# A change to a kernel

A Trainium2 kernel in raw Bass. Each change is traced through the code before it is run; then its result is given, and at the end why.

## The inputs

From the reference program:

~~~python
kernel_name = 'mk_perceiver_d2_seqx_r4_c86b9d'
~~~

The reference program's inputs, by name, type and shape:

~~~text
x: float32 [32, 64, 256]
ctx_768: float32 [32, 256, 192]
mask_BxS2_bk0: bool [32, 256]
L0_xattn_W_q: float32 [256, 512]
L0_xattn_W_k: float32 [192, 512]
L0_xattn_W_v: float32 [192, 512]
L0_xattn_W_o: float32 [512, 256]
L0_xattn_b_o: float32 [256]
L0_attn_wq: float32 [256, 256]
L0_attn_wk_a: float32 [64, 256]
L0_attn_wk_b: float32 [256, 64]
L0_attn_wv_a: float32 [64, 256]
L0_attn_wv_b: float32 [256, 64]
L0_attn_wo: float32 [256, 256]
L0_ffn_weight: float32 [256, 256]
L0_ffn_ln_gamma: float32 [256]
L0_ffn_ln_beta: float32 [256]
L1_xattn_Wq: float32 [256, 256]
L1_xattn_bq: float32 [256]
L1_xattn_Wk: float32 [256, 192]
L1_xattn_bk: float32 [256]
L1_xattn_Wv: float32 [256, 192]
L1_xattn_bv: float32 [256]
L1_xattn_Wo: float32 [256, 256]
L1_xattn_bo: float32 [256]
L1_attn_ln_scale: float32 [256]
L1_attn_ln_bias: float32 [256]
L1_attn_W_hidden: float32 [256, 1024]
L1_attn_b_hidden: float32 [1024]
L1_attn_W_qk: float32 [256, 128]
L1_attn_b_qk: float32 [128]
L1_attn_os_weight: float32 [2, 128]
L1_attn_os_bias: float32 [2, 128]
L1_attn_W_out: float32 [512, 256]
L1_attn_b_out: float32 [256]
L1_ffn_router_w: float32 [160, 256]
L1_ffn_expert_bias: float32 [160]
L1_ffn_w_gate: float32 [160, 128, 256]
L1_ffn_w_down: float32 [160, 256, 128]
L1_ffn_w_gate_shared: float32 [128, 256]
L1_ffn_w_down_shared: float32 [256, 128]
~~~

## The kernel

This version passes the check below. Parts that the changes do not touch are left out, as marked.

~~~python
from contextlib import ExitStack
from math import sqrt
import numpy as np
import concourse.bass as bass
from concourse import mybir
F32 = mybir.dt.float32
I32 = mybir.dt.int32
U32 = mybir.dt.uint32
U8 = mybir.dt.uint8
ALU = mybir.AluOpType
ACT = mybir.ActivationFunctionType
AX = mybir.AxisListType
P = 128
BATCHES, SEQ, DIM = 32, 64, 256
CTX, CDIM = 256, 192
TILES = BATCHES * SEQ // P
H0, D0 = 8, 64
H1, D1 = 16, 16
TOKENS = BATCHES * SEQ
EXPERTS, TOPK, INTER = 160, 8, 128
BLOCKS = -(-((TOKENS * TOPK + EXPERTS * (P - 1)) // P) // 4) * 4
ROWS = BLOCKS * P
PAIRS = TOKENS * TOPK
PAGES = (PAIRS + EXPERTS * (P - 1)) // P
EARLY = 8
PAGE_BITS = 16
WIDE = 272
NEG = -3.4028234663852886e38
class Chain:
    def __init__(self, nc, ctx, eng, name):
        self.eng, self.sem, self.n = eng, ctx.enter_context(nc.semaphore(name)), 0
    def link(self, ins):
        self.n += 1
        ins.then_inc(self.sem, 1)
        self.eng.wait_ge(self.sem, self.n)
    def reset(self):
        if self.n:
            self.eng.sem_clear(self.sem)
        self.n = 0
# ... lines 40 to 53 left out
def bc(ap, axis, n):
    shape = list(ap.shape)
    shape[axis] = n
    return ap.broadcast_to(shape)
def phase2_weights(a, sb):
    loads = []
    def const(dst, src):
        loads.append((dst, src))
    def weights(name, rows, cols, p=P):
        w = sb(name, [p, rows // p, cols])
        const(w[:, :, :], a[name].rearrange("(c p) n -> p c n", p=p))
        return w
    def spread(name, n):
        w = sb(name, [P, n])
        const(w[:, :], bc(a[name].rearrange("(a n) -> a n", a=1), 0, P))
        return w
    def column(name, n):
        w = sb(name, [P, n])
        const(w[:, :], a[name])
        return w
    wf = weights("wf", DIM, DIM)
    wqd, wod = weights("wqd", DIM, DIM), weights("wod", DIM, DIM)
    wka, wkb = weights("wka2", P, DIM), weights("wkb2", P, DIM)
# ... lines 77 to 97 left out
    def __init__(self, nc, sem, name, plan):
        self.name, self.plan = name, plan
        self.sem = {e: sem(f"{name}_{e}") for e in ("pe", "dve", "act", "pool")}
        self.per, self.at = plan.get(name, ({e: 0 for e in self.sem}, {}))
        self.n, self.seen = {}, {}
    def done(self, i, e, ins, event):
        n = self.n.setdefault(i, {k: 0 for k in self.sem})
        n[e] += 1
        assert self.at.get(event, (e, n[e])) == (e, n[e]) and not any(v[e] for k, v in self.n.items() if k > i), (self.name, event, i)
        self.seen[event] = (e, n[e])
        self.plan[self.name] = (n, self.seen)
        ins.then_inc(self.sem[e], 1)
    def wait(self, eng, events, i):
        if i >= 0:
            e, k = max(self.at.get(event, ("pe", 1)) for event in ([events] if isinstance(events, str) else events))
            eng.wait_ge(self.sem[e], i * self.per[e] + k)
def weave(parts):
    due = []
    for start, part in parts:
        due.append([start + next(part), len(due), start, part])
    while due:
        due.sort()
        first = due[0]
        at = next(first[3], None)
        if at is None:
            due.remove(first)
        else:
            first[0] = max(first[0], first[2] + at)
def later_keys(nc, a, G, D, bank, cT, kT, vv, weights, s_ctx):
    pe, act, sp = nc.tensor, nc.scalar, nc.sync
    wka, wkb, wva, wvb, bkd = weights
    def keys_values(i, banks_free=None):
        z = i % 2
        yield -6.24
        G.wait(sp, "v3", i - 2)
        sp.dma_start(cT[z][:, :, :], a["ctx2"][i]).then_inc(s_ctx[z], 16)
        yield 8.64
        pe.wait_ge(s_ctx[z], (i // 2 + 1) * 16)
        if i == 0:
            banks_free()
        for m in range(2):
            D.wait(pe, f"e{4 + m}", i - 1)
            pe.matmul(bank[m][:, :], wka[:, 0, m * P:(m + 1) * P], cT[z][:, 0, :], start=True, stop=False)
        yield 13.06
        for m in range(2):
            r = slice(64 * m, 64 * m + 64)
            G.done(i, "pe", pe.matmul(bank[m][:, :], wkb[r, 0, m * P:(m + 1) * P], cT[z][r, 1, :], start=False, stop=True), f"k{m}")
        for m in range(2):
            yield (1.78, 15.72)[m]
            G.wait(act, f"k{m}", i)
            D.wait(act, "s1", i - 2)
            G.done(i, "act", act.activation(kT[z][:, m, :], bank[m][:, :], ACT.Identity, bias=bkd[:, m:m + 1]), f"k{m}e")
        yield -239.21
        for m in range(2):
            D.wait(pe, f"e{6 + m}", i - 1)
        for t in range(2):
            yield (-151.75, 20.80)[t]
            cols = slice(t * DIM, (t + 1) * DIM)
            for m in range(2):
                q = 2 * m + t
                pe.matmul(bank[2 + m][:, cols], cT[z][:, 0, q * P:(q + 1) * P], wva[:, 0, :], start=True, stop=False)
            for m in range(2):
                q, r = 2 * m + t, slice(64 * m, 64 * m + 64)
                G.done(i, "pe", pe.matmul(bank[2 + m][:, cols], cT[z][r, 1, q * P:(q + 1) * P], wvb[r, 0, :], start=False, stop=True), f"v{q}")
        for m in range(2):
            yield (21.90, -289.55)[m]
            G.wait(act, f"v{2 * m + 1}", i)
            D.wait(act, "pv", i - 2)
            G.done(i, "act", act.copy(vv[z][:, 2 * m:2 * m + 2, :], bank[2 + m][:, :].rearrange("p (c n) -> p c n", c=2)), f"v{m}e")
    return keys_values
def phase2(nc, a, turns, keys_values, routes, rings, sem, bank, X, XN, ident, small, dchain, pool_waits, resident, kT, vv, qs, qb, bg2, sc):
# ... lines 169 to 172 left out
    with ph:
        def sb(name, shape, dt=F32):
            return ph.enter_context(nc.sbuf_tensor(name, shape, dt))
        def pair(name, shape, dt=F32):
            return [sb(f"{name}{z}", shape, dt) for z in range(2)]
# ... lines 178 to 213 left out
        before = pair("before", [P, EXPERTS])
# ... lines 215 to 237 left out
        pe.wait_ge(s_max, 2)
        pe.matmul(bank[7][:, 0:1], ones[0:1, 0, :], sc[0:1, 3:4], start=True, stop=True).then_inc(s_max, 1)
        dve.wait_ge(s_max, 3)
        link(dve.tensor_copy(sc[:, 2:3], bank[7][:, 0:1]))
# ... lines 242 to 250 left out
        C, D, E, F, R, G = turns
        V, W, Y = (Count(nc, sem, n) for n in ("common_turn", "common_up", "common_down"))
        def halves(b):
            return b[:, 0:2 * P].rearrange("p (c n) -> p c n", c=2)
        def mean_var(S, i, st, x, name, scale=1.0, shift=1e-5):
            link(dve.bn_stats(st[:, 0:6], x))
            link(dve.bn_aggr(st[:, 6:8], st[:, 0:6]))
            S.done(i, "dve", dve.tensor_scalar(st[:, 8:9], st[:, 7:8], scale, shift, ALU.mult, ALU.add), name)
        def power(st):
            return pool.tensor_tensor(st[:, 9:10], st[:, 8:9], small[:, 0:1], ALU.pow)
# ... lines 261 to 564 left out
        def grow(j):
            R.wait(pool, "spot", j)
            R.wait(pool, "ids", j - 1)
            pool.tensor_scalar(grown[:, 0, :], need[:, :], float(P), None, ALU.mult)
            step(pool.tensor_tensor(grown[:, 1, :], need[:, :], fresh[:, 1, :], ALU.mult))
            pool.tensor_tensor(room[:, :], room[:, :], grown[:, 0, :], ALU.add)
            pool.tensor_tensor(lift[:, :], lift[:, :], grown[:, 0, :], ALU.add)
            R.done(j, "pool", pool.tensor_tensor(origin[:, :], origin[:, :], grown[:, 1, :], ALU.add), "grown")
        def stage_f(j):
# ... lines 574 to 643 left out
            for k in range(TOPK):
                yield (47.60, -147.38, -265.62, -402.66, -929.45, -425.55, -194.73, -197.20)[k]
                R.wait(pool, "ids", j)
                pool.indirect_dma_start(out=xs_d, out_offset=bass.IndirectOffsetOnAxis(ap=slot_id[z][:, k:k + 1], axis=0),
                                        in_=xw[z][:, k, :], in_offset=None, bounds_check=last_row, oob_is_err=False).then_inc(s_rows[z], 16)
            if j == TILES - 1:
                grow(j)
        def first_weights():
            yield -20.90
            sp.wait_ge(s_rows[0], 16 * TOPK)
            with nc.allow_non_contiguous_dma(reason="one word of each page"):
                sp.dma_start(todo_row[0:1, 0:EARLY], page_words(xs_d)[0:1, 0:EARLY, :].rearrange("p q o -> p (q o)")).then_inc(s_todo, 16)
            sp.wait_ge(s_todo, 16)
            D.wait(sp, "pv", TILES - 1)
            for r in range(EARLY):
                load_weights(sp, a, todo_row, r, w[r], s_w[r])
        def common_in():
            for n in range(TILES // 2):
                yield 1.60 * n
                if n == 0:
                    D.wait(sp, [f"pT{u}" for u in range(8)], TILES - 1)
                V.wait(sp, "pe", n - 3)
                for z in range(2):
                    sp.wait_ge(s_xf[z], (n + 1) * 16)
                sp.dma_start(ex[:, 5 + n % 3, :].rearrange("p (g n) -> p g n", g=2), xf_d.rearrange("(q g p) n -> q p g n", g=2, p=P)[n]).then_inc(s_common[n % 3], 16)
# ... lines 669 to 682 left out
        def common_up():
            for n in range(TILES // 2):
                yield 2.20 * n
                V.wait(pe, "act", n)
                W.wait(pe, "act", n - 2)
                for c in range(2):
                    last = pe.matmul(bank[2 + n % 2][:, 0:DIM], wgs[:, c, :], ex[:, n % 2, c * DIM:(c + 1) * DIM], start=(c == 0), stop=(c == 1))
                W.done("pe", last)
                W.wait(act, "pe", n)
                Y.wait(act, "pe", n - 2)
                W.done("act", act.activation(ex[:, 4, n % 2 * DIM:n % 2 * DIM + DIM], bank[2 + n % 2][:, 0:DIM], ACT.Silu))
        def common_down():
            for n in range(TILES // 2):
                yield 2.20 * n
                if n == 0:
                    D.wait(pe, "norm", TILES - 1)
                    E.wait(pe, ("x4", "x5"), TILES - 1)
                W.wait(pe, "act", n)
                Y.wait(pe, "dve", n - 3)
                for z in range(2):
                    at = n % 2 * DIM + z * P
                    last = pe.matmul(bank[4 + n % 3][:, z * DIM:(z + 1) * DIM], ex[:, 4, at:at + P], wds[:, 0, :], start=True, stop=True)
                Y.done("pe", last)
        def common_out():
            for n in range(TILES // 2):
                yield 2.20 * n
                Y.wait(dve, "pe", n)
                Y.done("dve", dve.tensor_tensor(X[:, 2 * n:2 * n + 2, :], bank[4 + n % 3][:, :].rearrange("p (g n) -> p g n", g=2), X[:, 2 * n:2 * n + 2, :], ALU.add))
# ... lines 711 to 722 left out
    def __init__(self, nc, sem, name):
        self.sem = {e: sem(f"{name}_{e}") for e in ("pe", "dve", "act")}
    def done(self, e, ins):
        ins.then_inc(self.sem[e], 1)
    def wait(self, eng, e, b):
        if b >= 0:
            eng.wait_ge(self.sem[e], b + 1)
def page_words(xs_d):
    return xs_d.rearrange("(q p) w -> p q w", p=P)[:, :, DIM + 1:DIM + 2]
def load_weights(sp, a, todo_row, q, dst, s_w):
    e = sp.value_load(todo_row[0:1, q:q + 1].bitcast(U32))
    sp.dma_start(dst, a["wexp"][bass.ds(e, 1)].rearrange("a p n -> (a p) n"), bounds_check="skip_entire_dma").then_inc(s_w, 16)
def experts(nc, a, sem, bank, ident, todo_row, xs_d, y_d, X, tops, rates, spots, wts, spare, rings, dchain, out):
    pe, dve, act, pool, sp = nc.tensor, nc.vector, nc.scalar, nc.gpsimd, nc.sync
    DEEP = 8
    UP, DOWN, AHEAD, STRIDE, WEIGHED = 2, 4, 6, 87, 12
    DOUBLES = 16
    ex, pT, xw, slot_id, w, xgT, h, s_rows, s_todo, s_w = rings
    ph = ExitStack()
    with ph:
        xg = ph.enter_context(nc.sbuf_tensor("xg", [P, DOUBLES, 2, WIDE], F32))
        y = ph.enter_context(nc.sbuf_tensor("y", [P, DEEP, DIM], F32))
        zw = ph.enter_context(nc.sbuf_tensor("zw", [P, TILES, TOPK], F32))
        total = ph.enter_context(nc.sbuf_tensor("total", [P, 4, TILES], F32))
        junk = ph.enter_context(nc.sbuf_tensor("junk", [P, 2, EXPERTS], F32))
# ... lines 748 to 753 left out
        T, U, D = (Count(nc, sem, n) for n in ("turn", "up", "down"))
# ... lines 755 to 759 left out
        def load(b):
            z = b % DEEP
            D.wait(sp, "pe", b - DEEP)
            load_weights(sp, a, todo_row, 2 * steps[b // 2] + b % 2, w[z], s_w[z])
        def load_rows(d):
            gone = d - DOUBLES
            if gone >= 0:
                T.wait(act, "pe", 2 * gone + 1)
                b = 2 * gone + 1
                act.wait_ge(s_y[b % DEEP], (b // DEEP + 1) * 16)
            act.dma_start(xg[:, d % DOUBLES, :, :], doubles[steps[d]]).then_inc(s_g[d % DOUBLES], 16)
        def turn(b):
            z, bk = b % DEEP, bank[b % 4]
            d = b // 2
            pe.wait_ge(s_g[d % DOUBLES], (d // DOUBLES + 1) * 16)
            T.wait(pe, "dve", b - 4)
            for c in range(2):
                last = pe.transpose(bk[:, c * P:(c + 1) * P], xg[:, d % DOUBLES, b % 2, c * P:(c + 1) * P], ident[:, :])
            T.done("pe", last)
            T.wait(dve, "pe", b)
            U.wait(dve, "pe", b - DEEP)
            T.done("dve", dve.tensor_copy(xgT[z][:, :, :], bk[:, 0:2 * P].rearrange("p (c n) -> p c n", c=2)))
        def up(b):
            z, bk = b % DEEP, bank[4 + b % 2]
            pe.wait_ge(s_w[z], (b // DEEP + 1) * 16)
            T.wait(pe, "dve", b)
            U.wait(pe, "act", b - 2)
            for c in range(2):
                last = pe.matmul(bk[:, 0:P], w[z][:, c * P:(c + 1) * P], xgT[z][:, c, :], start=(c == 0), stop=(c == 1))
            U.done("pe", last)
            U.wait(act, "pe", b)
            D.wait(act, "pe", b - DEEP)
            U.done("act", act.activation(h[z][:, :], bk[:, 0:P], ACT.Silu))
        def down(b):
# ... lines 794 to 803 left out
            pool.indirect_dma_start(out=y_d, out_offset=bass.IndirectOffsetOnAxis(ap=who, axis=0), in_=y[:, z, :],
                                    in_offset=None, bounds_check=last_pair, oob_is_err=False).then_inc(s_y[z], 16)
        def weigh(b):
            t, k = divmod(b, WEIGHED)
# ... lines 808 to 824 left out
        def spread(n):
            if n == 0:
                act.wait_ge(s_wts, 1)
            t, k = diags[n // TOPK], n % TOPK
            act.activation(diag[n], ident[:, :], ACT.Copy, scale=wts[:, t, k:k + 1]).then_inc(s_diag, 1)
# ... lines 830 to 853 left out
        RING = len(g)
# ... lines 855 to 875 left out
        for t in diags:
# ... lines 877 to 881 left out
            for k in range(TOPK):
                last = pe.matmul(bk[:, 0:DIM], diag[n * TOPK + k], g[t % RING][:, k, :], start=False, stop=(k == TOPK - 1))
            last.then_inc(s_mix, 1)
        pairs = [t for t in range(TILES) if sums[t] == "d"]
        for i in range(0, len(pairs), 2):
            for k in range(TOPK):
                for z in range(2):
                    t = pairs[i + z]
                    if k == 0:
# ... lines 891 to 893 left out
                        prev = X[:, t, :]
                    else:
                        dve.wait_ge(s_sum[z], i // 2 * TOPK + k)
                        prev = y[:, 2 * ((i + z) % 4) + (k - 1) % 2, :]
# ... lines 898 to 900 left out
        for t in range(TILES):
            n = place[t]
            if sums[t] == "p":
                act.wait_ge(s_mix, n + 1)
                act.copy(X[:, t, :], bank[n % 4][:, 0:DIM]).then_inc(s_copy, 1)
                act.wait_ge(s_copy, n + 1)
                act.dma_start(outs[t], X[:, t, :]).then_inc(s_out, 16)
            else:
                act.wait_ge(s_sum[n % 2], (n // 2 + 1) * TOPK)
                act.dma_start(outs[t], y[:, 2 * (n % 4) + (TOPK - 1) % 2, :]).then_inc(s_o[n % 4], 16)
# ... lines 911 to 913 left out
def phase1_weights(a, sb):
    groups = {"k": [], "q": [], "m": [], "v": [], "o": []}
    def load(group, name, shape, dst, src):
        buf = sb(name, shape)
        groups[group].append((dst(buf), src))
        return buf
    whole = lambda w: w[:, :]
    wka = load("k", "wk0a", [P, 512], whole, a["wk0a"])
    wkb = load("k", "wk0b", [P, 512], whole, a["wk0b"])
    wq = load("q", "wq0", [P, 2, 512], lambda w: w[:, :, :], a["wq0"].rearrange("(c p) n -> p c n", p=P))
    bo = load("m", "bo0", [P, DIM], whole, bc(a["bo0"].rearrange("(a n) -> a n", a=1), 0, P))
# ... lines 925 to 932 left out
    groups["o"].append((wraw[:, 0:2, :], a["wqs"].rearrange("(c p) n -> p c n", p=P)))
    groups["o"].append((wraw[0:64, 2, :], a["wkb"]))
    wlb = load("o", "wlb", [P, DIM], lambda w: w[64:128, :], a["wvb"])
    wla = load("o", "wla", [P, 2, P], lambda w: w[:, :, 0:64], a["wka"].rearrange("(c p) n -> p c n", p=P))
    groups["o"].append((wla[:, :, 64:128], a["wva"].rearrange("(c p) n -> p c n", p=P)))
    wos = load("o", "wos", [P, 2, DIM], lambda w: w[:, :, :], a["wos"].rearrange("(c p) n -> p c n", p=P))
    gam = load("o", "gam", [P, DIM], whole, bc(a["gam"].rearrange("(a n) -> a n", a=1), 0, P))
    bet = load("o", "bet", [P, DIM], whole, bc(a["bet"].rearrange("(a n) -> a n", a=1), 0, P))
    rope = load("o", "rope", [P, 2 * P], whole, bc(a["c_rope"], 0, P))
    return (wka, wkb, wq, bo, mk, wva, wvb, wo, wraw, wlb, wla, wos, gam, bet, rope, pTB), groups
def phase1(nc, a, plan, keys_values, sem, bank, X, XN, ident, head, small, dchain, resident, loads, prepared, sc, amaxes, xs_d):
    pe, dve, act, pool, sp = nc.tensor, nc.vector, nc.scalar, nc.gpsimd, nc.sync
    ph = ExitStack()
    with ph:
        def sb(name, shape, dt=F32):
            return ph.enter_context(nc.sbuf_tensor(name, shape, dt))
        def pair(name, shape, dt=F32):
            return [sb(f"{name}{z}", shape, dt) for z in range(2)]
        (wka, wkb, wq, bo, mk, wva, wvb, wo, wraw, wlb, wla, wos, gam, bet, rope, pTB), groups = phase1_weights(a, sb)
        tern, wf, wod = resident[0], resident[1], resident[3]
        bqd, bvd, bod, bg, bqk, cones = (resident[k] for k in (8, 10, 11, 16, 18, 28))
# ... lines 954 to 956 left out
        idle = sb("idle", [1, 2])
        cT = pair("cT1", [P, 2, 512])
        kT, cN = pair("kTA", [P, 4, 512]), pair("cNA", [P, 4, CDIM])
        stA = sb("stA", [P, 16])
        xnA = sb("xnA", [P, DIM])
# ... lines 962 to 967 left out
        pT = sb("pTA", [P, 4, 2, 2, P])
        low, high = pair("mixlow", [P, 2, 256]), pair("mixhigh", [P, 4, 2, 64])
        oT = sb("oTA", [P, 4, P])
        x1 = pair("x1", [P, DIM])
# ... lines 972 to 983 left out
        oTB = sb("oTB", [P, 2, P])
        t3 = sb("t3", [P, 2, DIM])
        s_setup, s_id, s_clear, s_load = sem("s_setup"), sem("s_id"), sem("s_clear"), sem("s_load")
        s_first, s_others = sem("s_first_x"), sem("s_other_x")
# ... lines 988 to 994 left out
        def fetch(queue, group):
            for dst, src in groups[group]:
                queue.dma_start(dst, src).then_inc(s_group[group], 16)
        def fetched(eng, group):
            eng.wait_ge(s_group[group], 16 * len(groups[group]))
# ... lines 1000 to 1007 left out
        for p in range(2):
            pool.memset(high[p][:, :, :, :], 0.0).then_inc(s_setup, 1)
        pool.memset(zeros[:, 0:DIM], 0.0).then_inc(s_setup, 1)
        pool.memset(zeros[:, DIM:DIM + 1].bitcast(U32), PAIRS).then_inc(s_setup, 1)
        pool.memset(zeros[:, DIM + 1:WIDE].bitcast(U32), EXPERTS).then_inc(s_setup, 1)
        for e in (dve, act, pool):
            e.wait_ge(s_setup, 7)
        K, Q, A, B = (Turns(nc, sem, n, plan) for n in ("K", "Q", "A", "B"))
        def mean_var(S, i, st, x, name, scale=1.0, shift=1e-5):
            link(dve.bn_stats(st[:, 0:6], x))
            link(dve.bn_aggr(st[:, 6:8], st[:, 0:6]))
            S.done(i, "dve", dve.tensor_scalar(st[:, 8:9], st[:, 7:8], scale, shift, ALU.mult, ALU.add), name)
        def power(st):
            return pool.tensor_tensor(st[:, 9:10], st[:, 8:9], small[:, 0:1], ALU.pow)
        def keys(i):
            z = i % 2
            yield -287.91
            K.wait(sp, "k3", i - 2)
            sp.dma_start(cT[z][:, :, :], a["ctx2"][i]).then_inc(s_ctx[z], 16)
            A.wait(sp, ("low0", "low1"), i - 2)
            sp.dma_start(cN[z][:, :, :], a["ctxn"][i]).then_inc(s_nat[z], 16)
            if i == 0:
                fetch(sp, "v")
                fetch(sp, "o")
                sp.dma_start(X[:, 1:TILES, :], xs[:, 1:TILES, :]).then_inc(s_others, 16)
            if i == 1:
                for dst, src in loads:
                    sp.dma_start(dst, src).then_inc(s_load, 16)
            for p in range(2):
                yield (8.91, -208.03)[p]
                if p == 0:
                    if i == 0:
                        fetched(pe, "k")
                    pe.wait_ge(s_ctx[z], (i // 2 + 1) * 16)
                for m in (2 * p, 2 * p + 1):
                    A.wait(pe, f"{('low', 'high')[m % 2]}{p}e", i - 1)
                    pe.matmul(bank[m][:, :], wka[:, m * P:(m + 1) * P], cT[z][:, 0, :], start=True, stop=False)
            for p in range(2):
                yield (15.24, -17.35)[p]
                for m in (2 * p, 2 * p + 1):
                    r = slice(64 * (m % 2), 64 * (m % 2) + 64)
                    K.done(i, "pe", pe.matmul(bank[m][:, :], wkb[r, m * P:(m + 1) * P], cT[z][r, 1, :], start=False, stop=True), f"k{m}")
        def keys_out(i):
            z = i % 2
            for m in range(4):
                yield (17.12, -13.34, 20.53, -44.59)[m]
                K.wait(act, f"k{m}", i)
                A.wait(act, "s1", i - 2)
                K.done(i, "act", act.copy(kT[z][:, m, :], bank[m][:, :]), f"k{m}e")
        def queries(i):
            z = i % 2
            yield 9.89
            if i == 0:
                dve.wait_ge(s_first, 16)
                pool.wait_ge(s_first, 16)
            if i == 1:
                dve.wait_ge(s_others, 16)
                pool.wait_ge(s_others, 16)
            mean_var(Q, i, stA, X[:, i, :], "var")
            yield -641.07
            Q.wait(pool, "var", i)
            Q.done(i, "pool", power(stA), "rstd")
            yield -113.64
            Q.wait(dve, "rstd", i)
            Q.wait(dve, "xnT", i - 1)
            Q.done(i, "dve", dve.tensor_scalar(xnA[:, :], X[:, i, :], stA[:, 6:7], stA[:, 9:10], ALU.subtract, ALU.mult), "xn")
            yield -560.85
            if i == 0:
                fetched(pool, "m")
                fetched(dve, "m")
            A.wait(pool, "x1", i - 2)
            Q.done(i, "pool", pool.tensor_tensor(xb[z][:, :], X[:, i, :], bo[:, :], ALU.add), "xb")
            dve.tensor_scalar(mb[:, :], mk[:, i, :], 1.0, -NEG, ALU.subtract, ALU.mult)
            yield -52.07
            Q.wait(pe, "xn", i)
            A.wait(pe, "pT2e", i - 1)
            if i == 0:
                pe.wait_ge(s_id, 16)
            for c in range(2):
                last = pe.transpose(bank[4][:, c * P:(c + 1) * P], xnA[:, c * P:(c + 1) * P], ident[:, :])
            Q.done(i, "pe", last, "xnT")
            yield 13.62
            Q.wait(act, "xnT", i)
            Q.wait(act, "q", i - 1)
            Q.done(i, "act", act.copy(xT[:, :, :], bank[4][:, 0:2 * P].rearrange("p (c n) -> p c n", c=2)), "xT")
            yield -43.15
            if i == 0:
                fetched(pe, "q")
            Q.wait(pe, "xT", i)
            for m in range(4):
                for c in range(2):
                    last = pe.matmul(bank[4][:, m * P:(m + 1) * P], wq[:, c, m * P:(m + 1) * P], xT[:, c, :], start=(c == 0), stop=(c == 1))
            Q.done(i, "pe", last, "q")
            yield 3.78
            Q.wait(act, "q", i)
            A.wait(act, "s1", i - 1)
            Q.done(i, "act", act.copy(qT[:, :, :], bank[4][:, :].rearrange("p (m n) -> p m n", m=4)), "qT")
        def unit(i, j):
            yield (24.05, 25.92, 26.68, 31.27)[j]
# ... lines 1107 to 1126 left out
            yield (27.28, 30.19, 32.08, 33.98)[j]
            A.wait(pool, f"rec{j}", i)
            A.done(i, "pool", pool.tensor_tensor(sm[:, j, :, :], sm[:, j, :, :], bc(rec[:, 2 * j:2 * j + 2].rearrange("p (n o) -> p n o", o=1), 2, 256),
                                                 ALU.mult), f"nrm{j}")
            yield (27.58, 30.49, 32.38, 34.28)[j]
            A.wait(pe, f"nrm{j}", i)
            if j == 0:
                Q.wait(pe, "qT", i)
            elif j == 1:
                A.wait(pe, "x1", i - 1)
            else:
                A.wait(pe, f"pT{j - 2}e", i)
            for n in range(2):
                for c in range(2):
                    at = (2 * n + c) * P
                    last = pe.transpose(bank[4 + j % 2][:, at:at + P], sm[:, j, n, c * P:(c + 1) * P], ident[:, :])
            A.done(i, "pe", last, f"pT{j}")
            yield (-259.75, -51.49, -143.84, -189.52)[j]
            eng, en, copy = ((dve, "dve", dve.tensor_copy), (act, "act", act.copy))[j % 2]
            A.wait(eng, f"pT{j}", i)
            A.wait(eng, ("low0", "low1")[j // 2], i - 1)
            A.done(i, en, copy(pT[:, j, :, :, :].rearrange("p n c q -> p (n c q)"), bank[4 + j % 2][:, :]), f"pT{j}e")
        def attend(i):
            z = i % 2
            for p in range(2):
                yield (18.38, 20.41)[p]
                Q.wait(pe, "qT", i)
                for m in (2 * p, 2 * p + 1):
                    K.wait(pe, f"k{m}e", i)
                for n in range(2):
                    m = 2 * p + n
                    for b in range(2):
                        for g in range(2):
                            rows = slice(64 * g, 64 * g + 64)
                            last = pe.matmul(bank[2 * p + g][64 * b:64 * b + 64, 256 * n:256 * n + 256], qT[rows, m, 64 * b:64 * b + 64],
                                             kT[z][rows, m, 256 * b:256 * b + 256], start=True, stop=True)
                A.done(i, "pe", last, f"s{p}")
        def blend(i, p):
            z = i % 2
            yield (38.10, 41.03)[p]
            for j in (2 * p, 2 * p + 1):
                A.wait(pe, f"pT{j}e", i)
            pe.wait_ge(s_nat[z], (i // 2 + 1) * 16)
            rows = pT[:, 2 * p:2 * p + 2, :, :, :].rearrange("p j n c q -> p (j n) c q")
            for b in range(2):
                for c in range(2):
                    pe.matmul(bank[2 * p][:, 256 * b:256 * b + 256].rearrange("p (h q) -> p h q", h=4), cN[z][:, 2 * b + c, 0:P],
                              rows[:, :, c, 64 * b:64 * b + 64], start=(c == 0), stop=(c == 1))
            for c in range(2):
                for b in range(2):
                    last = pe.matmul(bank[2 * p + 1][64 * b:64 * b + 64, 0:256].rearrange("p (h q) -> p h q", h=4), cN[z][:, 2 * b + c, P:CDIM],
                                     rows[:, :, c, 64 * b:64 * b + 64], start=(c == 0), stop=(c == 1))
            A.done(i, "pe", last, f"low{p}")
            yield (39.30, 42.10)[p]
            A.wait(act, f"low{p}", i)
            A.wait(act, f"head{p}", i - 1)
            A.done(i, "act", act.copy(low[p][:, :, :], bank[2 * p][:, :].rearrange("p (b n) -> p b n", b=2)), f"low{p}e")
            yield (39.30, 42.10)[p]
            A.wait(dve, f"low{p}", i)
            A.wait(dve, f"head{p}", i - 1)
            for b in range(2):
                r = slice(64 * b, 64 * b + 64)
                last = dve.tensor_copy(high[p][r, :, b, :], bank[2 * p + 1][r, 0:256].rearrange("p (h q) -> p h q", h=4))
            A.done(i, "dve", last, f"high{p}e")
            yield (40.60, 43.40)[p]
            if i == 0:
                fetched(pe, "v")
            A.wait(pe, f"low{p}e", i)
            A.wait(pe, f"high{p}e", i)
            A.wait(pe, "pT3e", i)
            for n in range(2):
                for c in range(2):
                    for g in range(2):
                        k, m = 2 * g + n, 2 * p + n
                        cols = slice(D0 * (2 * m + g), D0 * (2 * m + g) + D0)
                        dst = bank[5][64 * g:64 * g + 64, m * P:(m + 1) * P].rearrange("p (b q) -> p b q", b=2)
                        last = pe.matmul(dst, (wva, wvb)[c][:, cols], low[p][:, :, 64 * k:64 * k + 64] if c == 0 else high[p][:, k, :, :],
                                         start=(c == 0), stop=(c == 1))
            A.done(i, "pe", last, f"head{p}")
        def gather(i):
            z = i % 2
            yield 45.00
            A.wait(act, ("head0", "head1"), i)
            A.wait(act, "yp", i - 1)
            A.done(i, "act", act.copy(oT[:, :, :], bank[5][:, :].rearrange("p (m n) -> p m n", m=4)), "oTe")
            yield -21.24
            if i == 0:
                fetched(pe, "o")
            A.wait(pe, "oTe", i)
            for m in range(4):
# ... lines 1217 to 1222 left out
        def latent(i):
# ... lines 1224 to 1242 left out
            B.wait(act, "qk", i - 1)
            B.done(i, "act", act.copy(xTB[:, :, :], bank[6][:, 0:2 * P].rearrange("p (c n) -> p c n", c=2)), "xT")
            yield -244.51
            B.wait(pe, "xT", i)
# ... lines 1247 to 1259 left out
            B.wait(act, "v", i - 1)
            B.done(i, "act", act.copy(lat[:, :], bank[7][:, 0:P]), "late")
            yield -150.07
            B.wait(pe, "late", i)
            for m in range(2):
                last = pe.matmul(bank[6][:, 256 + m * P:256 + (m + 1) * P], wlb[0:64, m * P:(m + 1) * P], lat[0:64, :], start=True, stop=True)
            B.done(i, "pe", last, "qk")
            wv = wlb[64:128, :].rearrange("p (u h d) -> p h u d", u=8, h=2)
            for b in range(2):
                for h in range(2):
                    last = pe.matmul(bank[7][64 * h:64 * h + 64, b * P:(b + 1) * P].rearrange("p (u d) -> p u d", u=8), lat[64:128, 64 * b:64 * b + 64],
                                     wv[:, h, :, :], start=True, stop=True)
            B.done(i, "pe", last, "v")
            yield 34.65
# ... lines 1274 to 1291 left out
        def half(i, f):
            yield (38.72, 39.32)[f]
            for c in (2 * f, 2 * f + 1):
# ... lines 1295 to 1298 left out
                for m in range(2):
                    for b in range(2):
                        at = 256 * f + P * m
                        last = pe.matmul(bank[6 + c % 2][64 * b:64 * b + 64, at:at + P], qTB[rows, m, 64 * b:64 * b + 64],
                                         kx[rows, m, b, :, :].rearrange("p h n -> p (h n)"), start=True, stop=True)
                B.done(i, "pe", last, f"s{c}")
            for c in (2 * f, 2 * f + 1):
                yield (-348.73, -70.43, 32.36, -233.36)[c]
                src = bank[6 + c % 2][:, 256 * f:256 * f + 256].rearrange("p (h n) -> p h n", h=4)
                B.wait(dve, f"s{c}", i)
                link(dve.tensor_reduce(negm[:, c, :], src, AX.X, ALU.max, negate=True))
                B.wait(dve, f"pT{f}", i - 1)
                B.done(i, "dve", dve.tensor_tensor(pB[:, c, :].rearrange("p (h n) -> p h n", h=4), src,
# ... lines 1312 to 1329 left out
            B.wait(act, "pv", i - 1)
            B.done(i, "act", act.copy(pTB[:, 4 * f:4 * f + 4, :], bank[6 + f][:, :].rearrange("p (n q) -> p n q", n=4)), f"pT{f}e")
        def project(i):
            z = i % 2
# ... lines 1334 to 1345 left out
            for m in range(2):
                for b in range(2):
                    for c in range(4):
                        u, n = 4 * m + c, 4 * (c // 2) + 2 * (c % 2) + m
                        last = pe.matmul(bank[6][32 * c:32 * c + 32, P * m + 64 * b:P * m + 64 * b + 64], vx[:, b, u, :],
                                         pTB[:, n, 64 * b:64 * b + 64], start=True, stop=True)
            B.done(i, "pe", last, "pv")
            B.wait(pe, "recx", i)
# ... lines 1354 to 1358 left out
            B.wait(act, "ot", i - 1)
            B.done(i, "act", act.copy(recT[:, :], bank[7][:, 0:DIM]), "recTe")
            yield -156.31
            B.wait(dve, "pv", i)
# ... lines 1363 to 1379 left out
            yield -272.43
            link(dve.scalar_tensor_tensor(out=t3[:, 0, :], in0=X[:, i, :], scalar=stB[:, 6:7], in1=gam[:, :], op0=ALU.subtract, op1=ALU.mult))
            yield -263.40
            B.wait(dve, "rstd3", i)
            link(dve.scalar_tensor_tensor(out=XN[:, i, :], in0=t3[:, 0, :], scalar=stB[:, 9:10], in1=bet[:, :], op0=ALU.mult, op1=ALU.add))
            B.done(i, "dve", dve.tensor_reduce(amaxes[:, i:i + 1], XN[:, i, :], AX.X, ALU.max, apply_absolute_value=True), "xn3")
        def clearing():
            for i in range(TILES):
                yield 28.0 * i
                if i == 0:
                    act.wait_ge(s_setup, 7)
                act.dma_start(spaces[i], bc(zeros[:, :].rearrange("p (q m) -> p q m", q=1), 1, BLOCKS // TILES)).then_inc(s_clear, 16)
        def rotate():
            yield -19.74
            fetched(dve, "o")
            cos, sin = rope[:, 0:P], rope[:, P:2 * P]
            for dst, src, np_ in ((wqs[:, 0, :], wraw[:, 0, :], P), (wqs[:, 1, :], wraw[:, 1, :], P), (wlb[0:64, :], wraw[0:64, 2, :], 64)):
                yield 114.24
                s4 = src.rearrange("p (n t) -> p t n", t=2)
                d4 = dst.rearrange("p (n t) -> p t n", t=2)
                tmp, tmp2 = t3[0:np_, 0, 0:P], t3[0:np_, 0, P:2 * P]
                dve.tensor_tensor(tmp, s4[:, 1, :], sin[0:np_], ALU.mult)
                link(dve.tensor_tensor(tmp2, s4[:, 0, :], cos[0:np_], ALU.mult))
                dve.tensor_tensor(d4[:, 0, :], tmp2, tmp, ALU.subtract)
                tmp, tmp2 = t3[0:np_, 1, 0:P], t3[0:np_, 1, P:2 * P]
                dve.tensor_tensor(tmp, s4[:, 0, :], sin[0:np_], ALU.mult)
                link(dve.tensor_tensor(tmp2, s4[:, 1, :], cos[0:np_], ALU.mult))
                link(dve.tensor_tensor(d4[:, 1, :], tmp2, tmp, ALU.add))
            dve.memset(idle[:, 1:2], 0.0).then_inc(s_rot, 1)
        def prepare():
            yield -7.07
            for e in (dve, pe):
                e.wait_ge(s_load, 16 * len(loads))
            dve.tensor_reduce(sc[:, 0:1], wf[:, :, :], AX.XY, ALU.add, apply_absolute_value=True).then_inc(s_prep, 1)
            dve.tensor_scalar(bqd[:, :], bqd[:, :], 0.25, None, ALU.mult).then_inc(s_prep, 1)
            dve.tensor_scalar(bqk[:, :], bqk[:, :], 0.5, None, ALU.mult)
            dve.tensor_scalar(qs[:, :], head[:, :], 0.25, None, ALU.mult)
            dve.tensor_scalar(bg2[:, :], bg[:, :], 0.5, None, ALU.mult)
            for c in range(2):
                last = dve.tensor_scalar(both[:, c, :], cones[:, 0, :], bvd[:, c:c + 1], None, ALU.mult)
            last.then_inc(s_prep, 1)
            yield -383.52
            B.wait(pe, "x2", 0)
            pe.wait_ge(s_prep, 3)
            pe.matmul(bank[7][:, 256:257], cones[:, 0, :], sc[:, 0:1], start=True, stop=True)
            for c in range(2):
                last = pe.matmul(bank[7][:, 0:DIM], both[:, c, :], wod[:, c, :], start=(c == 0), stop=(c == 1))
            last.then_inc(s_prep, 1)
            yield -5.73
            dve.wait_ge(s_prep, 4)
            link(dve.tensor_scalar(sc[:, 1:2], bank[7][:, 256:257], 1.0 / (DIM * DIM), None, ALU.mult))
            dve.tensor_tensor(bod[:, :], bank[7][:, 0:DIM], bod[:, :], ALU.add).then_inc(s_prep, 1)
            yield -489.28
            link(dve.tensor_scalar(sc[:, 5:6], sc[:, 1:2], 1e-5, None, ALU.add))
            link(dve.reciprocal(sc[:, 6:7], sc[:, 5:6]))
            for m in range(2):
                dve.tensor_scalar(qb[:, m, :], head[:, :], bqd[:, m:m + 1], None, ALU.mult)
            yield -0.43
            link(dve.tensor_scalar(wtmp[:, :, :], wf[:, :, :], sc[:, 6:7], None, ALU.mult))
            link(dve.tensor_scalar(tern[:, :, :], wtmp[:, :, :], 0.5, None, ALU.is_gt))
            yield -244.21
            link(dve.tensor_scalar(wtmp[:, :, :], wtmp[:, :, :], -0.5, None, ALU.is_lt))
            link(dve.tensor_tensor(tern[:, :, :], tern[:, :, :], wtmp[:, :, :], ALU.subtract))
        def banks_free():
            for q in range(4):
                A.wait(pe, f"{('low', 'high')[q % 2]}{q // 2}e", TILES - 1)
        period = 33.66
        parts = [(564.85, keys_values(0, banks_free)), (40.00, clearing()), (-96.69, rotate()), (85.08, prepare())]
        for i in range(TILES):
            at = i * period
            parts += [(at, keys(i)), (at, keys_out(i)), (at, queries(i)), (at, attend(i)), (at, gather(i)), (at, blend(i, 0)), (at, blend(i, 1)), (at + 25.40, latent(i)), (at + 25.40, project(i))]
            parts += [(at, unit(i, j)) for j in range(4)] + [(at + 25.70, half(i, f)) for f in range(2)]
        weave(parts)
        B.wait(dve, "xn3", TILES - 1)
        dve.tensor_reduce(sc[:, 7:8], amaxes[:, :], AX.X, ALU.max).then_inc(s_prep, 1)
        pe.wait_ge(s_prep, 6)
        sp.wait_ge(s_clear, 16 * TILES)
        dchain.reset()
    nc.all_engine_barrier()
def program(nc, a, out, plan):
    ctx = ExitStack()
    with ctx:
        dve, pool = nc.vector, nc.gpsimd
        def sb(name, shape, dt=F32):
            return ctx.enter_context(nc.sbuf_tensor(name, shape, dt))
        bank = [ctx.enter_context(nc.psum_tensor(f"bank{k}", [P, 512], F32)) for k in range(8)]
        def sem(name):
            return ctx.enter_context(nc.semaphore(name))
        X = sb("X", [P, TILES, DIM])
        XN = sb("XN", [P, TILES, DIM])
        amaxes = sb("amaxes", [P, TILES])
        ident = sb("ident", [P, P])
        head = sb("head", [P, 2])
# ... lines 1473 to 1477 left out
        xs_d = nc.dram_tensor("xs_d", (ROWS, WIDE), F32, kind="Internal").ap()
        xf_d = nc.dram_tensor("xf_d", (TOKENS, DIM), F32, kind="Internal").ap()
        y_d = nc.dram_tensor("y_d", (PAIRS, DIM), F32, kind="Internal").ap()
# ... lines 1481 to 1483 left out
        turns = [Turns(nc, sem, n, plan) for n in "CDEFRG"]
        cT, kT, vv = [sb("cT20", [P, 2, 512])], [sb("kTC0", [P, 2, 512])], [sb("vvC0", [P, 4, DIM])]
        keys_values = later_keys(nc, a, turns[5], turns[1], bank, cT, kT, vv, resident[4:8] + resident[9:10], [sem(f"s_ctx2{z}") for z in range(2)])
        phase1(nc, a, plan, keys_values, sem, bank, X, XN, ident, head, small, dchain, resident, loads, prepared, sc, amaxes, xs_d)
        cT.append(sb("cT21", [P, 2, 512]))
        kT.append(sb("kTC1", [P, 2, 512]))
        vv.append(sb("vvC1", [P, 4, DIM]))
        tops, spots = sb("tops", [P, TILES, TOPK]), sb("spots", [P, TILES, EXPERTS])
# ... lines 1492 to 1499 left out
        phase2(nc, a, turns, keys_values, (tops, rates, spots, todo_row, xs_d, xf_d), rings, sem, bank, X, XN, ident, small, dchain, pool_waits, resident,
               kT, vv, *prepared[0:3], sc)
        spare = [buf.rearrange("p m n -> p (m n)") for buf in (cT[0][:, :, :], cT[1][:, :, :], kT[0][:, :, :], kT[1][:, :, :], vv[0][:, :, :], vv[1][:, :, :])]
        experts(nc, a, sem, bank, ident, todo_row, xs_d, y_d, X, tops, rates, spots, wts, spare, rings, dchain, out)
def lay_out(i):
    c = np.ascontiguousarray
    t = lambda k: c(np.asarray(i[k]).T)
    keys = np.asarray(i["ctx_768"]).reshape(TILES, 512, CDIM).transpose(0, 2, 1)
    d = {
        "x": np.asarray(i["x"]).reshape(TILES, P, DIM),
        "ctx2": c(np.stack([keys[:, 0:P], np.concatenate([keys[:, P:], keys[:, P:]], axis=1)], axis=2)),
        "ctxn": c(np.asarray(i["ctx_768"]).reshape(TILES, 4, P, CDIM).transpose(0, 2, 1, 3)),
        "mask": np.asarray(i["mask_BxS2_bk0"]).reshape(TILES, 512),
        "wq0": np.asarray(i["L0_xattn_W_q"]),
        "wo0": np.asarray(i["L0_xattn_W_o"]), "bo0": np.asarray(i["L0_xattn_b_o"]),
        "wqs": t("L0_attn_wq"), "wka": t("L0_attn_wk_a"), "wkb": t("L0_attn_wk_b"), "wva": t("L0_attn_wv_a"),
        "wvb": t("L0_attn_wv_b"), "wos": t("L0_attn_wo"),
        "gam": np.asarray(i["L0_ffn_ln_gamma"]), "bet": np.asarray(i["L0_ffn_ln_beta"]),
# ... lines 1518 to 1540 left out
def kernel(**inputs):
    import concourse.bacc as bacc
    from concourse.bass_utils import run_bass_kernel_spmd
    arrays = lay_out(inputs)
    plan = {}
    for _ in range(2):
        nc = bacc.Bacc("TRN2", target_bir_lowering=False, num_devices=1)
        a = {n: nc.dram_tensor(f"in_{n}", v.shape, mybir.dt.from_np(v.dtype), kind="ExternalInput").ap() for n, v in arrays.items()}
        out = nc.dram_tensor("out", (TOKENS, DIM), F32, kind="ExternalOutput").ap()
        program(nc, a, out, plan)
    r = run_bass_kernel_spmd(nc, [{f"in_{n}": v for n, v in arrays.items()}], core_ids=[0])
    return r.results[0]["out"].reshape(BATCHES, SEQ, DIM)
~~~

## The check

Each version is built for the chip and then run in the instruction-level simulator with its race detector on. The run must end, and the outputs must be finite and agree with the reference within bounds. A version can fail by a data race, a semaphore race, a deadlock, NaN or inf, wrong values, a read of memory that it has not written, or a refusal by the build. The simulator fills memory that was never written with NaN and refuses most reads of bytes that still belong to an earlier tile. The race detector takes semaphore waits and drains, with what follows from them, as order. Queue order serves between TensorE's matmuls and transposes, except in the row-tile case below; on another engine it does not order a compute instruction's write after an earlier compute instruction's read, whatever the distance. It also counts as data races, when nothing orders them, two engines on one PSUM bank and 32-partition quadrant, reads included; two matmuls from different row tiles of one tiling mode into one bank and quadrant; and two Pool instructions in which different Q7 cores both read or both write the same 16 partitions, the cores being counted from each operand's start partition. A wait on an engine's compute instruction covers its earlier compute instructions. Most reads of SBUF or PSUM bytes last written under another tensor's name are refused, padding included.

## Change 1, to the kernel above

~~~diff
--- before.py
+++ after.py
@@ -1034,26 +1034,28 @@
                 for dst, src in loads:
                     sp.dma_start(dst, src).then_inc(s_load, 16)
             for p in range(2):
-                yield (8.91, -208.03)[p]
+                yield (8.91, 13.50)[p]
                 if p == 0:
                     if i == 0:
                         fetched(pe, "k")
                     pe.wait_ge(s_ctx[z], (i // 2 + 1) * 16)
                 for m in (2 * p, 2 * p + 1):
-                    A.wait(pe, f"{('low', 'high')[m % 2]}{p}e", i - 1)
-                    pe.matmul(bank[m][:, :], wka[:, m * P:(m + 1) * P], cT[z][:, 0, :], start=True, stop=False)
-            for p in range(2):
-                yield (15.24, -17.35)[p]
+                    if p == 0:
+                        A.wait(pe, f"t{m}", i - 1)
+                    else:
+                        K.wait(pe, f"k{m - 2}e", i)
+                    pe.matmul(bank[m % 2][:, :], wka[:, m * P:(m + 1) * P], cT[z][:, 0, :], start=True, stop=False)
+                yield (11.00, 16.00)[p]
                 for m in (2 * p, 2 * p + 1):
                     r = slice(64 * (m % 2), 64 * (m % 2) + 64)
-                    K.done(i, "pe", pe.matmul(bank[m][:, :], wkb[r, m * P:(m + 1) * P], cT[z][r, 1, :], start=False, stop=True), f"k{m}")
+                    K.done(i, "pe", pe.matmul(bank[m % 2][:, :], wkb[r, m * P:(m + 1) * P], cT[z][r, 1, :], start=False, stop=True), f"k{m}")
         def keys_out(i):
             z = i % 2
             for m in range(4):
                 yield (17.12, -13.34, 20.53, -44.59)[m]
                 K.wait(act, f"k{m}", i)
                 A.wait(act, "s1", i - 2)
-                K.done(i, "act", act.copy(kT[z][:, m, :], bank[m][:, :]), f"k{m}e")
+                K.done(i, "act", act.copy(kT[z][:, m, :], bank[m % 2][:, :]), f"k{m}e")
         def queries(i):
             z = i % 2
             yield 9.89
@@ -1151,8 +1153,12 @@
             for p in range(2):
                 yield (18.38, 20.41)[p]
                 Q.wait(pe, "qT", i)
-                for m in (2 * p, 2 * p + 1):
-                    K.wait(pe, f"k{m}e", i)
+                if p == 0:
+                    for m in range(4):
+                        K.wait(pe, f"k{m}e", i)
+                else:
+                    A.wait(pe, "low1e", i - 1)
+                    A.wait(pe, "high1e", i - 1)
                 for n in range(2):
                     m = 2 * p + n
                     for b in range(2):
@@ -1166,27 +1172,32 @@
             yield (38.10, 41.03)[p]
             for j in (2 * p, 2 * p + 1):
                 A.wait(pe, f"pT{j}e", i)
+            if p == 0:
+                A.wait(pe, ("t2", "t3"), i)
+            else:
+                A.wait(pe, "low0e", i)
+                A.wait(pe, "high0e", i)
             pe.wait_ge(s_nat[z], (i // 2 + 1) * 16)
             rows = pT[:, 2 * p:2 * p + 2, :, :, :].rearrange("p j n c q -> p (j n) c q")
             for b in range(2):
                 for c in range(2):
-                    pe.matmul(bank[2 * p][:, 256 * b:256 * b + 256].rearrange("p (h q) -> p h q", h=4), cN[z][:, 2 * b + c, 0:P],
+                    pe.matmul(bank[2][:, 256 * b:256 * b + 256].rearrange("p (h q) -> p h q", h=4), cN[z][:, 2 * b + c, 0:P],
                               rows[:, :, c, 64 * b:64 * b + 64], start=(c == 0), stop=(c == 1))
             for c in range(2):
                 for b in range(2):
-                    last = pe.matmul(bank[2 * p + 1][64 * b:64 * b + 64, 0:256].rearrange("p (h q) -> p h q", h=4), cN[z][:, 2 * b + c, P:CDIM],
+                    last = pe.matmul(bank[3][64 * b:64 * b + 64, 256 * p:256 * p + 256].rearrange("p (h q) -> p h q", h=4), cN[z][:, 2 * b + c, P:CDIM],
                                      rows[:, :, c, 64 * b:64 * b + 64], start=(c == 0), stop=(c == 1))
             A.done(i, "pe", last, f"low{p}")
             yield (39.30, 42.10)[p]
             A.wait(act, f"low{p}", i)
             A.wait(act, f"head{p}", i - 1)
-            A.done(i, "act", act.copy(low[p][:, :, :], bank[2 * p][:, :].rearrange("p (b n) -> p b n", b=2)), f"low{p}e")
+            A.done(i, "act", act.copy(low[p][:, :, :], bank[2][:, :].rearrange("p (b n) -> p b n", b=2)), f"low{p}e")
             yield (39.30, 42.10)[p]
             A.wait(dve, f"low{p}", i)
             A.wait(dve, f"head{p}", i - 1)
             for b in range(2):
                 r = slice(64 * b, 64 * b + 64)
-                last = dve.tensor_copy(high[p][r, :, b, :], bank[2 * p + 1][r, 0:256].rearrange("p (h q) -> p h q", h=4))
+                last = dve.tensor_copy(high[p][r, :, b, :], bank[3][r, 256 * p:256 * p + 256].rearrange("p (h q) -> p h q", h=4))
             A.done(i, "dve", last, f"high{p}e")
             yield (40.60, 43.40)[p]
             if i == 0:
@@ -1441,8 +1452,9 @@
             link(dve.tensor_scalar(wtmp[:, :, :], wtmp[:, :, :], -0.5, None, ALU.is_lt))
             link(dve.tensor_tensor(tern[:, :, :], tern[:, :, :], wtmp[:, :, :], ALU.subtract))
         def banks_free():
-            for q in range(4):
-                A.wait(pe, f"{('low', 'high')[q % 2]}{q // 2}e", TILES - 1)
+            A.wait(pe, ("t0", "t1"), TILES - 1)
+            A.wait(pe, ("low1e", "low0e"), TILES - 1)
+            A.wait(pe, "high1e", TILES - 1)
         period = 33.66
         parts = [(564.85, keys_values(0, banks_free)), (40.00, clearing()), (-96.69, rotate()), (85.08, prepare())]
         for i in range(TILES):
~~~

### Trace

1. Hunks in order.
 - `keys`: projections m=0..3 move from `bank[m]` to `bank[m % 2]`. Yields become 8.91, 11.00, 13.50, 16.00. PE waits become A `t0`/`t1` of i-1 for p=0 and K `k0e`/`k1e` of i for p=1.
 - `keys_out`: ACT reads `bank[m % 2]`; its yields are unchanged.
 - `attend`: p=0 waits `k0e`..`k3e`; p=1 waits `low1e`/`high1e` of i-1.
 - `blend`: both p use bank 2 for the low part and bank 3 for the high part, at columns 256p..256p+255. New waits are (`t2`,`t3`) for p=0 and `low0e`/`high0e` for p=1. The DVE copy reads `bank[3][r, 256p:256p+256]`.
 - `banks_free`: waits on (`t0`,`t1`), (`low1e`,`low0e`) and `high1e` of the last turn.

2. Shapes and operands. `bank[m % 2][:, :]` is [128, 512] fp32, one 2 KiB bank. `bank[3][.., 256*p:256*p+256]` is 256 columns per half, so p=1 ends at 512. All are TensorE writes with fp32 ACT/DVE reads. No operand rule is broken and no SBUF is added.

3. Accumulation groups in banks 0 and 1. For m=0, `start=True` at 8.91 and `stop=True` at 11.00. For m=2 in the same bank, `start=True` at 13.50 comes after `K.wait(pe, "k0e", i)`. The groups do not overlap, and the copy of `k0` is ordered before the overwrite. This closes by that wait as far as data is concerned.

4. Score banks. `attend` p=0 writes banks 0 and 1 after `k2e`,`k3e`, so ACT's last key reads precede it. p=1 writes banks 2 and 3 after `low1e` (ACT on bank 2) and `high1e` (DVE on bank 3) of i-1. Both readers are covered.

5. Blend banks. p=0 overwrites bank 2/3 scores after `t2`,`t3`. The instructions that would carry `t0`..`t3` lie in the left-out part of `unit`, so their engine and exact read are not judged. p=1 `start=True` in bank 3 clears written-bits over the bank in the touched quadrants, as the Trainium skill's PSUM page states. The p=0 group there is already finished, and `high0e` has been awaited, so its data was consumed.

6. The new PE waits on ACT must also fit the issue order of both queues. `weave` runs the body after a yield at max(previous time, start + yield), so a yield whose start + yield is not later than the previous time means directly after the previous body. For i=0, start is 0. The entries that matter are:
 - `keys(0)`: 8.91 (m=0,1 first halves), 11.00 (`k0`,`k1` done), 13.50 (waits `k0e`,`k1e`, then m=2,3 first halves), 16.00 (`k2`,`k3`).
 - `keys_out(0)`: 17.12 (`k0e`), then -13.34 clamps to 17.12 (`k1e`), 20.53 (`k2e`), and -44.59 clamps to 20.53 (`k3e`).
 - `queries(0)`: 9.89, with the next four yields negative and held at 9.89, the last of them being the PE transposes `xnT`. Then 13.62 (ACT `xT`), -43.15 clamps to 13.62 (PE `q`), and 3.78 clamps to 13.62 (ACT `qT`).

7. Resulting queue orders, turn 0.
 - PE: keys first halves m=0,1 (8.91); `xnT` (9.89); `k0`,`k1` (11.00); wait `k0e`, m=2, wait `k1e`, m=3 (13.50); wait `xT`, `q` matmuls (13.62); and so on.
 - ACT: wait `xnT`, `xT` (13.62); wait `q`, `qT` (13.62); wait `k0`, `k0e` copy (17.12); and so on.

8. Question: can PE pass `K.wait(pe, "k0e", 0)`? In the second build the plan holds `k0e` as (act, 1), so the wait is `K_act >= 0*4 + 1`. The K ACT semaphore is raised only by `K.done(i, "act", act.copy(kT...), f"k{m}e")` in `keys_out`. That first copy sits on ACT behind `Q.wait(act, "q", i)`.

9. Question: can ACT pass `Q.wait(act, "q", 0)`? Q's PE events in a turn are `xnT` = 1 and `q` = 2, so the wait is `Q_pe >= 2`. `xnT` has given 1. The second increment is on the last `wq` matmul, issued on PE at 13.62, behind the blocked 13.50 wait. A wait stops its engine's own stream, so PE does not reach the `q` matmuls. The PE reordering described in the Trainium skill's TensorE page only pulls LDWEIGHTS ahead; MATMULs stay in program order.

10. The cycle closes: PE waits for `k0e` (`K_act` 0, needs 1); ACT waits for `q` (`Q_pe` 1, needs 2); `q` is behind the PE wait and `k0e` is behind the ACT wait. It holds whatever the durations. Could another part put `k0e` earlier on ACT? `keys_out` is the only issuer and its first yield is 17.12 > 13.62. Could `q` come before 13.50 on PE? It follows the ACT `xT` body in the same generator at 13.62. Neither escape exists.

11. Did the old order avoid this? There the keys bodies waited only for A events of i-1. The first PE wait on a `k{m}e` of the same turn was in `attend` at 18.38, after `q` at 13.62 and after ACT had `k0e` in its queue at 17.12. The new wait at 13.50 creates the cycle.

12. Does anything fail before it? The asserts in `done` compare order and counts. Event order on each engine is the same in both builds, and turns are not issued out of order by the new yields: the K PE events keep the order `k0`,`k1`,`k2`,`k3`. The first build has an empty plan, so its waits are placeholders, and it is discarded. Bank accesses before the stall are keys m=0,1 in banks 0 and 1 and the transposes in bank 4, which are disjoint.

13. Remaining places. `attend` p=0 at 18.38 now waits `k2e`,`k3e`, queued on ACT at 20.53. That is a second, later inversion, whose closing would need the ACT entries between those times; it is not needed here. `banks_free` uses (`low1e`,`low0e`), both ACT, and `high1e` on DVE, so banks 2 and 3 are covered; its `t` events are again in left-out lines.

14. Weighing. The bank reuse is ordered for data where the printed lines show it. The certain failure is the PE/ACT cycle in turn 0, met before any score is computed and independent of timing. The forecast is that the run stops in a deadlock.

Verdict before the run: it deadlocks (chance of passing: 3 in 100).

### Result

The version deadlocked.

~~~text
DeadlockException: Deadlock detected!
simulate(): machine quiescent with 41 timeline(s) still parked — deadlock:
  core 0 I-117: parked on SemWait { wait: SyncWait { sync_type: semaphore, id: 145, ant_name: Some("K_pe"), wait_mode: sem_ge_imm, wait_value: Some(4), wait_reg: None }, receive_overhead_ns: 0 }
  core 0 I-171: parked on SemWait { wait: SyncWait { sync_type: semaphore, id: 147, ant_name: Some("K_act"), wait_mode: sem_ge_imm, wait_value: Some(1), wait_reg: None }, receive_overhead_ns: 29 }
  core 0 I-187: parked on SemWait { wait: SyncWait { sync_type: semaphore, id: 149, ant_name: Some("Q_pe"), wait_mode: sem_ge_imm, wait_value: Some(2), wait_reg: None }, receive_overhead_ns: 8 }
[cut]
~~~

## Trying a fix

Step 10 found this. I-171 is PE parked on K_act >= 1 for `k0e`; I-187 is ACT parked on Q_pe >= 2. I-117, SP wanting K_pe 4 for `k3`, follows. The list is cut. A repair must issue each key copy before its PE wait, including step 13's later inversion.

~~~diff
--- before.py
+++ after.py
@@ -1053,5 +1053,5 @@
             z = i % 2
             for m in range(4):
-                yield (17.12, -13.34, 20.53, -44.59)[m]
+                yield (12.00, -13.34, 17.12, -44.59)[m]
                 K.wait(act, f"k{m}", i)
                 A.wait(act, "s1", i - 2)
~~~

Copies `k0e` and `k1e` now issue at 12.00, after their matmuls at 11.00 and before the waits at 13.50. `k2e` and `k3e` issue at 17.12, between 16.00 and `attend` at 18.38. Order within K_act and all counts stay the same, and no memory is added. The remaining risk is `t0` to `t3`, likely the last score reads in left-out lines, whose order against the reused banks this patch does not alter. Chance of passing: 85 in 100.

The patched version passed the check.

The pass confirms that moving the copies ahead removes the deadlock; the patched version was not run on a chip. It cures: every bank move and wait stays. It gives up ScalarE's old order, `xT` and `qT` before `k0e`. "A repair must issue each key copy before its PE wait" is false: the original passed with `k2e`, `k3e` at 20.53 behind `attend`'s 20.41. Moving them to 17.12 was not tested alone.

## Why change 1 failed

The rule is that a wait holds every later instruction of its engine, so the increment it waits for must not stand behind a wait that itself needs work from behind the first wait. It comes from the code's in-order streams, whose order `weave` fixes by yield. The old kernel was protected because `q` at 13.62 stood ahead of TensorE's first same-turn key wait at 18.38. By the order rule of step 9 a chip would hang too (not run).

The trace in hindsight. The forecast was right, by the true cause. Steps 6 to 10 decided it. Step 11 is false in "waited only for A events of i-1": those bodies also waited by `fetched(pe, "k")` and on `s_ctx[z]`. Step 12 is false in "Bank accesses before the stall are keys m=0,1 in banks 0 and 1 and the transposes in bank 4": ScalarE's `xT` copy reads bank 4 as well, ordered by `xnT`. Neither alters the cycle. Step 13's second inversion, `k2e`,`k3e` at 20.53 against the wait at 18.38, is absent from the patched version, where they stand at 17.12; whether it alone would deadlock is not run. Steps 5 and 13 left the `t0` to `t3` lines open; the patched version's pass supports those waits in the simulator only.

To carry over. When a change adds a wait on another engine's work, as sharing a PSUM bank does here, write out the issue orders of the engines involved. Check that the work waited for is queued ahead of any wait that needs work behind the new wait, directly or through another engine.
